# A change to a kernel

A Trainium2 kernel in Tile for eight cores. Each change is traced through the code before it is run; then its result is given, and at the end why.

## The inputs

From the reference program:

~~~python
kernel_name = 'mk_flamingo_gated_d1_seqx_r4_d28227'
~~~

The reference program's inputs, by name, type and shape, before any split over the cores:

~~~text
x: bfloat16 [32, 112, 256]
ctx_1024: bfloat16 [32, 375, 256]
mask_1xSxS2_ff0: bfloat16 [1, 112, 375]
g_xattn: bfloat16 [1]
g_ffn: bfloat16 [1]
L0_xattn_kernel_q: bfloat16 [1, 1, 256, 256]
L0_xattn_kernel_k: bfloat16 [1, 1, 256, 256]
L0_xattn_kernel_v: bfloat16 [1, 1, 256, 256]
L0_xattn_bias_q: bfloat16 [256]
L0_xattn_bias_k: bfloat16 [256]
L0_xattn_bias_v: bfloat16 [256]
L0_ffn_q_w: bfloat16 [256, 256]
L0_ffn_q_b: bfloat16 [256]
L0_ffn_k_w: bfloat16 [256, 128]
L0_ffn_k_b: bfloat16 [128]
L0_ffn_v_w: bfloat16 [256, 128]
L0_ffn_v_b: bfloat16 [128]
L0_ffn_o_w: bfloat16 [256, 256]
L0_ffn_o_b: bfloat16 [256]
L0_ffn_router_w: bfloat16 [256, 8]
L0_ffn_router_b: bfloat16 [8]
L0_ffn_w1: bfloat16 [8, 256, 512]
L0_ffn_b1: bfloat16 [8, 512]
L0_ffn_w2: bfloat16 [8, 512, 256]
L0_ffn_b2: bfloat16 [8, 256]
~~~

## The kernel

This version passes the check below. Parts that the changes do not touch are left out, as marked.

~~~python
import contextlib
import math
import concourse.bass as bass
import concourse.tile as tile
from concourse import mybir
from concourse.masks import make_identity
BF = mybir.dt.bfloat16
F32 = mybir.dt.float32
U32 = mybir.dt.uint32
I32 = mybir.dt.int32
OP = mybir.AluOpType
AF = mybir.ActivationFunctionType
AX = mybir.AxisListType
NB, S, C, D = 4, 112, 375, 256
T, KT = 3, 125
E, F = 8, 512
NWARM = 8
FILL_SLACK, FILL_STEP = 0.25, 0.11
STAG = 4.0
VP_ACT = 2
S_GROUPS = ((0, 1, 2, 3),)
T_GROUPS = ((0, 1), (2, 3))
Q_ACT = ()
QH_ACT = (0, 1, 2, 3)
HSU_POOL = ()
HS_DVE = 1
PADS = 16
class Plan:
    def __init__(self):
        self.ops, self.bank, self.ready = [], {}, {}
    def op(self, eng, dur, fn, r=(), w=(), new=(), prio=0.0):
        self.ops.append(dict(eng=eng, dur=dur, fn=fn, r=list(r), w=list(w), new=list(new), prio=prio))
    def run(self, filler=None, window=0.06, lat=0.19, self_lat=0.13):
        ops = self.ops
        last_w, readers = {}, {}
# ... lines 36 to 108 left out
        self.ops, self.ready = [], {}
        return max(done.values())
def input_shard_spec():
    b = ("core_a", "core_b", "hbm")
    return {"x": (b, None, None), "ctx_1024": (b, None, None)}
def kernel(tc, ins, outs):
    nc = tc.nc
    out = outs[0]
    ins = {k: v[:] for k, v in ins.items()}
    with contextlib.ExitStack() as es:
        cp = es.enter_context(tc.tile_pool(name="const", bufs=1))
        wk = es.enter_context(tc.tile_pool(name="work", bufs=2))
        pp = es.enter_context(tc.tile_pool(name="psum", bufs=1, space=bass.MemoryType.PSUM))
        banks = [pp.tile([128, 512], F32, tag=f"bank{i}", name=f"bank{i}") for i in range(8)]
        plan = Plan()
        def ps(name, shape, dt=F32):
            ap = banks[plan.bank[name]][:]
            ap = ap.bitcast(dt) if dt != F32 else ap
            n = math.prod(shape[1:])
            ap = ap[0 : shape[0], 0:n]
            if len(shape) == 3:
                ap = ap.rearrange("p (a b) -> p a b", a=shape[1])
            return ap
        def ct(shape, dt, name):
            return cp.tile(shape, dt, name=name, tag=name)
        x_sb = ct([S, NB, D], BF, "x_sb")
        ctx_sb = ct([KT, NB, T * D], BF, "ctx_sb")
        cmain = ins["ctx_1024"][:, 0 : 120 * T].rearrange("b (p t) d -> p b (t d)", t=T)
        ctail = ins["ctx_1024"][:, 120 * T :].rearrange("b (p t) d -> p b (t d)", t=T)
        wq = ct([128, 2, D], BF, "wq")
        wkk = ct([128, 2, D], BF, "wkk")
        wv = ct([128, 2, D], BF, "wv")
        mask_sb = ct([S, C], BF, "mask_sb")
        bq_r = ct([128, 2], BF, "bq_r")
        bk_r = ct([128, 2], BF, "bk_r")
        g_r = ct([128, 2], BF, "g_r")
        bvp = ct([128, D], BF, "bvp")
        qw_r = ct([128, 2, D], BF, "qw_r")
        kw_r = ct([128, 2, 128], BF, "kw_r")
        vw = ct([128, 2, 128], BF, "vw")
        ow = ct([128, D], BF, "ow")
        rw = ct([128, 2, E], BF, "rw")
# ... lines 151 to 158 left out
        w2v = w2[:].rearrange("p (e d) -> p e d", d=D)
        w1d = ins["L0_ffn_w1"].rearrange("e (c p) f -> p (e c) f", p=128)
        w2d = ins["L0_ffn_w2"].rearrange("e (c p) d -> p (e c) d", p=128)
        kp_view = lambda n: ins[n][0, 0].rearrange("(c p) e -> p c e", p=128)
        with nc.allow_non_contiguous_dma(reason="small bias vectors"):
            nc.sync.dma_start(out=x_sb[:], in_=ins["x"].rearrange("b s d -> s b d"))
            nc.scalar.dma_start(out=ctx_sb[0:120, 0], in_=cmain[:, 0])
            nc.sync.dma_start(out=ctx_sb[120:125], in_=ctail)
            nc.scalar.dma_start(out=wkk[:], in_=kp_view("L0_xattn_kernel_k"))
            nc.scalar.dma_start(out=wq[:], in_=kp_view("L0_xattn_kernel_q"))
            nc.sync.dma_start(out=wv[:], in_=kp_view("L0_xattn_kernel_v"))
            nc.sync.dma_start(out=bk_r[:], in_=ins["L0_xattn_bias_k"].rearrange("(c p) -> p c", p=128))
            nc.sync.dma_start(out=bq_r[:], in_=ins["L0_xattn_bias_q"].rearrange("(c p) -> p c", p=128))
            nc.vector.memset(bvp[:], 0.0)
            nc.sync.dma_start(out=bvp[0:1], in_=ins["L0_xattn_bias_v"].unsqueeze(0))
            nc.sync.dma_start(out=ctx_sb[0:120, 1], in_=cmain[:, 1])
            nc.sync.dma_start(out=mask_sb[:], in_=ins["mask_1xSxS2_ff0"][0])
            nc.sync.dma_start(out=g_r[:, 0:1], in_=ins["g_xattn"].unsqueeze(0).to_broadcast([128, 1]))
            nc.sync.dma_start(out=g_r[:, 1:2], in_=ins["g_ffn"].unsqueeze(0).to_broadcast([128, 1]))
            nc.sync.dma_start(out=qw_r[:], in_=ins["L0_ffn_q_w"].rearrange("(c p) e -> p c e", p=128))
            nc.sync.dma_start(out=kw_r[:], in_=ins["L0_ffn_k_w"].rearrange("(c p) e -> p c e", p=128))
            nc.sync.dma_start(out=vw[:], in_=ins["L0_ffn_v_w"].rearrange("(c p) e -> p c e", p=128))
            nc.sync.dma_start(out=ctx_sb[0:120, 2:4], in_=cmain[:, 2:4])
            nc.sync.dma_start(out=vb_r[:], in_=ins["L0_ffn_v_b"].rearrange("(c p) -> p c", p=128))
            nc.sync.dma_start(out=ow[:], in_=ins["L0_ffn_o_w"][0:128, :])
            nc.sync.dma_start(out=ob_r[:], in_=ins["L0_ffn_o_b"].rearrange("(c p) -> p c", p=128))
            nc.sync.dma_start(out=rw[:], in_=ins["L0_ffn_router_w"].rearrange("(c p) e -> p c e", p=128))
            nc.sync.dma_start(out=rb_r[:], in_=ins["L0_ffn_router_b"].unsqueeze(0).to_broadcast([S, E]))
        idb = ct([128, 128], BF, "idb")
        warm = ct([128, 512], BF, "warm")
        nc.vector.memset(warm[:], 0.0)
        make_identity(nc, idb[:])
        ctxT = [ct([128, 2, T, 128], BF, f"ctxT{i}") for i in range(NB)]
        mhalf = ct([S, NB], F32, "mhalf")
        nc.gpsimd.memset(mhalf[:], -0.5)
        for i in range(NB):
            nc.gpsimd.memset(ctxT[i][:, :, :, KT:128], 0.0)
        idf = ct([128, 128], F32, "idf")
        nc.vector.tensor_copy(idf[:], idb[:])
        cmat = ct([S, S + 1], F32, "cmat")
        nc.vector.tensor_scalar(cmat[:, 0:S], idf[0:S, 0:S], -1.0 / S, None, OP.add)
        nc.vector.memset(cmat[:, S : S + 1], 1.0 / S)
        onesp = ct([128, 128], BF, "onesp")
        nc.vector.memset(onesp[:], 0.0)
        nc.vector.memset(onesp[0:1], 1.0)
        onesf = ct([S, 128], BF, "onesf")
        nc.vector.memset(onesf[:], 1.0)
        wq4 = ct([128, 2, 4, 128], BF, "wq4")
        wk4 = ct([128, 2, 4, 128], BF, "wk4")
        qb4 = ct([128, 128], BF, "qb4")
        blk = ct([128, 4, S], BF, "blk")
        nc.vector.memset(wq4[:], 0.0)
        nc.vector.memset(wk4[:], 0.0)
        nc.vector.memset(qb4[:], 0.0)
        qbv = ins["L0_ffn_q_b"].rearrange("(g j k) -> j g k", g=4, j=4)
        with nc.allow_non_contiguous_dma(reason="small bias vectors"):
            for g in range(4):
                nc.sync.dma_start(out=qb4[0:4, 32 * g : 32 * g + 8], in_=qbv[:, g, 0:8])
        iota = ct([128, E], F32, "iota")
        nc.gpsimd.iota(iota[:], pattern=[[1, E]], base=0, channel_multiplier=0, allow_small_or_imprecise_dtypes=True)
        iotap = ct([128, 1], F32, "iotap")
        nc.gpsimd.iota(iotap[:], pattern=[[0, 1]], base=0, channel_multiplier=1, allow_small_or_imprecise_dtypes=True)
        mpad = [ct([S, 128], BF, f"mpad{i}") for i in range(NB)]
        mT = [ct([128, S], BF, f"mT{i}") for i in range(NB)]
        sel = ct([128, 4, 128], BF, "sel")
        sel_r = ct([128, 4], F32, "sel_r")
        nc.gpsimd.memset(sel_r[:], 0.0)
        for g in range(4):
            nc.gpsimd.affine_select(
                out=sel_r[:], in_=sel_r[:], pattern=[[-1, 4]], compare_op=OP.not_equal, fill=-1.0,
                base=-32 * g, channel_multiplier=1,
            )
        V9 = [ct([S, 16, 9], BF, f"v9_{i}") for i in range(NB)]
        Pt = [ct([S, 16 * S + PADS], BF, f"P{i}") for i in range(NB)]
        Qt = [ct([128, 4 * S + PADS], BF, f"Q{i}") for i in range(NB)]
        Kt = [ct([128, 4 * S + PADS], BF, f"K{i}") for i in range(NB)]
        sTt = [ct([128, T * S + PADS], BF, f"sT{i}") for i in range(NB)]
        mlact = [ct([128, 2 * S + PADS], BF, f"mlac{i}") for i in range(NB)]
        h1t = [ct([128, 4 * S + PADS], BF, f"h1_{i}") for i in range(NB)]
        hsct = [ct([128, 2 * S + PADS], BF, f"hsc{i}") for i in range(NB)]
        ebase = ct([S, E], F32, "ebase")
        nc.gpsimd.memset(ebase[:], math.e)
        for i in range(NB):
            nc.gpsimd.memset(sTt[i][:, T * S :], 0.0)
            nc.gpsimd.memset(hsct[i][:, 2 * S :], 0.0)
            nc.gpsimd.memset(Qt[i][:, 4 * S :], 0.0)
            nc.gpsimd.memset(Kt[i][:, 4 * S :], 0.0)
            nc.gpsimd.memset(Pt[i][:, 16 * S :], 0.0)
            nc.gpsimd.memset(mlact[i][:, 2 * S :], 0.0)
            nc.gpsimd.memset(h1t[i][:, 4 * S :], 0.0)
        nc.gpsimd.memset(b1_sb[:], 0.0)
        nc.gpsimd.memset(b2_sb[:], 0.0)
        nc.sync.dma_start(out=b1_sb[0:E], in_=ins["L0_ffn_b1"])
        nc.sync.dma_start(out=b2_sb[0:E], in_=ins["L0_ffn_b2"])
        for h in range(2):
            nc.sync.dma_start(out=w1v[:, h * 8 : h * 8 + 8], in_=w1d[:, h * 8 : h * 8 + 8])
            nc.sync.dma_start(out=w2v[:, h * 16 : h * 16 + 16], in_=w2d[:, h * 16 : h * 16 + 16])
        bq = ct([128, 2], F32, "bq")
        qb = ct([128, 4], F32, "qb")
        bk = ct([128, 2], F32, "bk")
        tg = ct([128, 2], F32, "tg")
        maskT = ct([128, T, S], F32, "maskT")
# ... lines 261 to 263 left out
        qT = ct([128, 2, NB, S], BF, "qT")
        qpT = ct([128, 2, NB, S], BF, "qpT")
        x2 = ct([S, NB, D], F32, "x2")
        hs = ct([S, NB, D], F32, "hs")
        hsu = ct([128, NB, 2, S], BF, "hsu")
        mean = ct([128, NB, 2], F32, "mean")
        mhl = ct([128, NB, 2, 2], BF, "mhl")
# ... lines 271 to 281 left out
        P, V, A, G = "PE", "DVE", "ACT", "POOL"
        op = plan.op
        plan.ready.update(
            x=3.8, ctx0=4.4, ctail=4.5, wkk=4.9, wq=5.3, wv=5.7, bk_r=5.8, bq_r=5.9, bvp=6.2, ctx1=7.1, mask=7.4, g=7.8,
            qw=8.5, kw=8.9, vw=9.2, qb4=12.0, ctx23=10.8, vb=10.9, ow=11.1, ob=11.2, rw=11.4, rb=11.7, b1=30.0, b2=30.0, w=26.0,
        )
        plan.ready.update(idb=2.3, start=0.8, cst=2.9)
        def one(f, *a, **k):
            return lambda: f(*a, **k)
        def wqcopy(c):
            nc.gpsimd.tensor_copy(
                wq4[:, c].rearrange("p j (g k) -> p g j k", k=32)[:, :, :, 0:8],
                qw_r[:, c].rearrange("p (g j k) -> p g j k", g=4, j=4)[:, :, :, 0:8],
            )
        def wkcopy(c):
            nc.gpsimd.tensor_copy(
                wk4[:, c].rearrange("p j (g k) -> p g j k", k=32)[:, :, :, 0:8],
                kw_r[:, c].rearrange("p (g j k) -> p g j k", g=4, j=4),
            )
        op(V, 0.3, lambda: nc.vector.tensor_copy(sel[:], sel_r[:].unsqueeze(2).to_broadcast([128, 4, 128])), ["cst"], ["sel"])
        for i in range(NB):
            op(V, 0.1, one(nc.vector.memset, mpad[i][:], 0.0), ["cst"], [f"mp0_{i}"])
            op(V, 0.16, one(nc.vector.memset, V9[i][:], 1.0), ["cst"], [f"v90_{i}"])
        edum = ct([1, 1], F32, "edum")
        op(A, 1.3, one(nc.scalar.activation, edum[:], mhalf[0:1, 0:1], AF.Exp), ["start"], ["etab"])
        op(V, 0.07, one(nc.vector.tensor_scalar, tg[:], g_r[:], 2.0, 80.0, OP.mult, OP.min), ["g"], ["tg0"])
        op(A, 0.1, one(nc.scalar.activation, tg[:], tg[:], AF.Exp), ["tg0", "etab"], ["tg1"])
        op(V, 0.07, one(nc.vector.tensor_scalar, tg[:], tg[:], 1.0, None, OP.add), ["tg1"], ["tg2"])
        op(V, 0.09, one(nc.vector.reciprocal, tg[:], tg[:]), ["tg2"], ["tg3"])
        op(V, 0.07, one(nc.vector.tensor_scalar, tg[:], tg[:], -2.0, 1.0, OP.mult, OP.add), ["tg3"], ["tg"])
        op(V, 0.07, one(nc.vector.tensor_scalar, bq[:], bq_r[:], 1.0 / 16, None, OP.mult), ["bq_r"], ["bq"])
        op(V, 0.07, one(nc.vector.tensor_copy, bk[:], bk_r[:]), ["bk_r"], ["bk"])
        for c in range(2):
            op(G, 0.23, one(wqcopy, c), ["qw"], [f"wq4_{c}"])
            op(G, 0.23, one(wkcopy, c), ["kw"], [f"wk4_{c}"])
        def qb_mm():
            nc.tensor.matmul(ps("pqb", [128, 4]), qb4[:], idb[:, 0:4], start=True, stop=True)
        op(P, 0.05, qb_mm, ["qb4", "idb"], new=["pqb"])
        op(V, 0.07, lambda: nc.vector.tensor_copy(qb[:], ps("pqb", [128, 4])), ["pqb"], ["qb"])
        if Q_ACT:
            op(V, 0.25, lambda: nc.vector.tensor_copy(blk[:], idb[:, 0:4].unsqueeze(2).to_broadcast([128, 4, S])), ["idb", "cst"], ["blk"])
        def mask_mm():
            p = ps("pmask", [128, T, 128], BF)
            for t in range(T):
                nc.tensor.transpose(p[0:KT, t, 0:S], mask_sb[:, bass.ds(t, KT, T)], idb[0:S, 0:S])
        op(P, 0.2, mask_mm, ["mask", "idb"], new=["pmask"])
        op(V, 0.42, lambda: nc.vector.tensor_copy(maskT[0:KT], ps("pmask", [128, T, 128], BF)[0:KT, :, 0:S]), ["pmask"], ["maskT"])
        qs = {}
        for b in range(NB):
            op(V, 0.335, one(nc.vector.bn_stats, st[:, b], x_sb[:, b]), ["x"], [f"st{b}"])
            op(V, 0.075, one(nc.vector.bn_aggr, mv[:, b], st[:, b]), [f"st{b}"], [f"mv{b}"])
        for b0, b1 in ((0, 1), (1, NB)):
            k = f"{b0}"
            op(V, 0.07, one(nc.vector.tensor_scalar, rs[:, b0:b1], mv[:, b0:b1, 1], 1e-5, None, OP.add), [f"mv{b}" for b in range(b0, b1)], ["rsa" + k])
            op(G, 0.35 + 0.16 * (b1 - b0), one(nc.gpsimd.tensor_tensor, rs[:, b0:b1], rs[:, b0:b1], mhalf[:, b0:b1], OP.pow), ["rsa" + k], ["rs" + k])
            for b in range(b0, b1):
                q = ct([S, D], BF, f"q{b}")
                op(V, 0.256, one(nc.vector.tensor_scalar, q[:], x_sb[:, b], mv[:, b, 0:1], rs[:, b : b + 1], OP.subtract, OP.mult), ["rs" + k, f"mv{b}"], [f"q{b}"])
                def qtr(b=b, q=q):
                    p = ps(f"pq{b}", [128, 2, S], BF)
                    for c in range(2):
                        nc.tensor.transpose(p[:, c], q[:, c * 128 : (c + 1) * 128], idb[0:S, 0:S])
                op(P, 0.13, qtr, [f"q{b}", "idb"], new=[f"pq{b}"])
                op(A, 0.238, lambda b=b: nc.scalar.copy(qT[:, :, b], ps(f"pq{b}", [128, 2, S], BF)), [f"pq{b}"], [f"qT{b}"])
            for e in range(2):
                nm = f"pqp{k}{e}"
                n = (b1 - b0) * S
                def qp_mm(b0=b0, b1=b1, e=e, nm=nm, n=n):
                    p = ps(nm, [128, n])
                    for c in range(2):
                        nc.tensor.matmul(
                            p, wq[:, c, e * 128 : (e + 1) * 128], qT[:, c, b0:b1].rearrange("p b s -> p (b s)"),
                            start=c == 0, stop=c == 1,
                        )
                op(P, 0.05 + 0.00105 * n, qp_mm, [f"qT{b}" for b in range(b0, b1)] + ["wq"], new=[nm])
                op(
                    A, 0.28 + 0.00083 * n,
                    lambda b0=b0, b1=b1, e=e, nm=nm, n=n: nc.scalar.activation(
                        qpT[:, e, b0:b1].rearrange("p b s -> p (b s)"), ps(nm, [128, n]), AF.Relu, bias=bq[:, e : e + 1], scale=1.0 / 16
                    ),
                    [nm, "bq"], [f"qp{b}_{e}" for b in range(b0, b1)],
                )
        def batch(b):
            pr = -STAG * b
            ctok = ["ctx0", "ctail"] if b == 0 else ["ctx1", "ctail"] if b == 1 else ["ctx23", "ctail"]
            nm = lambda k: f"{k}_{b}"
            def o(eng, dur, fn, r=(), w=(), new=()):
                op(eng, dur, fn, [x if x[0] == "=" else x for x in r], w, new, prio=pr)
            def a1():
                p = ps(nm("pc"), [128, 6, 128], BF)
                for t in range(T):
                    for c in range(2):
                        nc.tensor.transpose(
                            p[:, c * T + t, 0:KT], ctx_sb[:, b, t * D + c * 128 : t * D + (c + 1) * 128], idb[0:KT, 0:KT]
                        )
            o(P, 0.45, a1, ctok + ["idb"], new=[nm("pc")])
            o(
                V, 0.455,
                lambda: nc.vector.tensor_copy(
                    ctxT[b][:].rearrange("p c t k -> p (c t) k")[:, :, 0:KT], ps(nm("pc"), [128, 6, 128], BF)[:, :, 0:KT]
                ),
                [nm("pc")], [nm("ctxT")],
            )
            kp = ct([128, 2, T * 128], BF, nm("kpT"))
            vp = ct([128, T, D], BF, nm("vp"))
            for e in range(2):
                def a2(e=e):
                    p = ps(nm(f"pk{e}"), [128, T * 128])
                    for c in range(2):
                        nc.tensor.matmul(
                            p, wkk[:, c, e * 128 : (e + 1) * 128], ctxT[b][:, c].rearrange("p t k -> p (t k)"),
                            start=c == 0, stop=c == 1,
                        )
                o(P, 0.41, a2, [nm("ctxT"), "wkk"], new=[nm(f"pk{e}")])
                o(
                    A, 0.464,
                    lambda e=e: nc.scalar.activation(kp[:, e], ps(nm(f"pk{e}"), [128, T * 128]), AF.Relu, bias=bk[:, e : e + 1]),
                    [nm(f"pk{e}"), "bk"], [nm(f"kp{e}")],
                )
            for t in range(T):
                def a3(t=t):
                    p = ps(nm(f"pvp{t}"), [128, D])
                    nc.tensor.matmul(p, onesp[:], bvp[:], start=True, stop=False)
                    for c in range(2):
                        nc.tensor.matmul(p, ctxT[b][:, c, t], wv[:, c], start=False, stop=c == 1)
                o(P, 0.41, a3, [nm("ctxT"), "wv", "bvp"], new=[nm(f"pvp{t}")])
                if t < VP_ACT:
                    o(A, 0.264, lambda t=t: nc.scalar.activation(vp[:, t], ps(nm(f"pvp{t}"), [128, D]), AF.Relu), [nm(f"pvp{t}")], [nm(f"vp{t}")])
                else:
                    o(V, 0.331, lambda t=t: nc.vector.tensor_scalar(vp[:, t], ps(nm(f"pvp{t}"), [128, D]), 0.0, None, OP.max), [nm(f"pvp{t}")], [nm(f"vp{t}")])
            def a4():
                p = ps(nm("ps"), [128, T, S])
                for t in range(T):
                    for e in range(2):
                        nc.tensor.matmul(p[:, t], kp[:, e, t * 128 : (t + 1) * 128], qpT[:, e, b], start=e == 0, stop=e == 1)
            o(P, 0.36, a4, [nm("kp0"), nm("kp1"), f"qp{b}_0", f"qp{b}_1"], new=[nm("ps")])
            o(
                V, 0.42,
                lambda: nc.vector.scalar_tensor_tensor(
                    sTt[b][0:KT, 0 : T * S].rearrange("p (t s) -> p t s", t=T), ps(nm("ps"), [128, T, S])[0:KT], 0.0, maskT[0:KT], OP.max, OP.add
                ),
                [nm("ps"), "maskT"], [nm("sT")],
            )
            def a5():
                p = ps(nm("po"), [128, D])
                for t in range(T):
                    nc.tensor.matmul(p, sTt[b][0:KT, t * S : t * S + 128], vp[0:KT, t], start=t == 0, stop=t == T - 1)
# ... lines 429 to 443 left out
            def a6():
                p = ps(nm("ph"), [128, 2, S + 1])
                for c in range(2):
                    nc.tensor.matmul(p[:, c], hs[:, b, c * 128 : (c + 1) * 128], cmat[:], start=True, stop=True)
# ... lines 448 to 459 left out
            else:
                o(
                    V, 0.302,
                    lambda: nc.vector.tensor_tensor(hsu[:, b], ph()[:, :, 0:S], mean[:, b].unsqueeze(2).to_broadcast([128, 2, S]), OP.add),
                    [nm("ph"), nm("mean")], [nm("hsu")],
                )
            o(G, 0.125, one(nc.gpsimd.tensor_copy, mhl[:, b, :, 0], mean[:, b]), [nm("mean")], [nm("mh")])
            o(G, 0.144, one(nc.gpsimd.tensor_tensor, mhl[:, b, :, 1], mean[:, b], mhl[:, b, :, 0], OP.subtract), [nm("mean"), nm("mh")], [nm("mhl")])
            t1 = ct([S, D], F32, nm("t1"))
            o(G, 0.894, one(nc.gpsimd.tensor_scalar, t1[:], hs[:, b], tg[0:S, 1:2], None, OP.mult), [nm("hs"), "tg"], [nm("t1")])
            o(G, 0.679, one(nc.gpsimd.tensor_tensor, acc[:, b], t1[:], x2[:, b], OP.add), [nm("t1"), nm("x2")], [nm("acc")])
            def qmm():
                p = ps(nm("pQ"), [128, 4, S])
                if b in Q_ACT:
                    nc.tensor.matmul(p.rearrange("p j s -> p (j s)"), qb4[:], blk[:].rearrange("p j s -> p (j s)"), start=True, stop=False)
                for j in range(4):
                    for c in range(2):
                        nc.tensor.matmul(p[:, j], wq4[:, c, j], hsu[:, b, c], start=c == 0 and b not in Q_ACT, stop=c == 1)
            def kmm():
                p = ps(nm("pK"), [128, 4, S])
                for j in range(4):
                    for c in range(2):
                        nc.tensor.matmul(p[:, j], wk4[:, c, j], hsct[b][:, c * S : (c + 1) * S], start=c == 0, stop=c == 1)
            def vmm():
                p = ps(nm("pV"), [128, 128])
                for c in range(2):
                    nc.tensor.matmul(p, hsct[b][:, c * S : c * S + 128], vw[:, c], start=c == 0, stop=c == 1)
            o(P, 0.47, kmm, [nm("hsc"), "wk4_0", "wk4_1"], new=[nm("pK")])
            o(A, 0.424, lambda: nc.scalar.copy(Kt[b][:, 0 : 4 * S], ps(nm("pK"), [128, 4 * S])), [nm("pK")], [nm("K")])
            if b in Q_ACT:
                o(P, 0.7, qmm, [nm("hsu"), "wq4_0", "wq4_1", "qb4", "blk"], new=[nm("pQ")])
                o(A, 0.424, lambda: nc.scalar.copy(Qt[b][:, 0 : 4 * S], ps(nm("pQ"), [128, 4 * S])), [nm("pQ")], [nm("Q")])
            else:
                o(P, 0.47, qmm, [nm("hsu"), "wq4_0", "wq4_1"], new=[nm("pQ")])
                o(
                    V, 0.535,
                    lambda: nc.vector.tensor_tensor(
                        Qt[b][:, 0 : 4 * S].rearrange("p (j s) -> p j s", j=4), ps(nm("pQ"), [128, 4, S]),
                        qb[:].unsqueeze(2).to_broadcast([128, 4, S]), OP.add,
                    ),
                    [nm("pQ"), "qb"], [nm("Q")],
                )
            o(P, 0.14, vmm, [nm("hsc"), "vw"], new=[nm("pV")])
            o(A, 0.158, lambda: nc.scalar.copy(V9[b][:, :, 0:8], ps(nm("pV"), [S, 16, 8])), [nm("pV"), f"v90_{b}"], [nm("V9")])
            def vmean():
                p = ps(nm("pvm"), [128, 1])
                for i, (c, h) in enumerate(((0, 0), (0, 1), (1, 0), (1, 1))):
                    nc.tensor.matmul(p, vw[:, c], mhl[:, b, c, h : h + 1], start=i == 0, stop=i == 3)
            vm = ct([128, 1], F32, nm("vm"))
            o(P, 0.12, vmean, [nm("mhl"), "vw"], new=[nm("pvm")])
            o(V, 0.07, lambda: nc.vector.tensor_tensor(vm[:], ps(nm("pvm"), [128, 1]), vb_r[:], OP.add), [nm("pvm"), "vb"], [nm("vm")])
            o(G, 0.125, one(nc.gpsimd.tensor_copy, vmhl[:, b, 0:1], vm[:]), [nm("vm")], [nm("vmh")])
            o(G, 0.142, one(nc.gpsimd.tensor_tensor, vmhl[:, b, 1:2], vm[:], vmhl[:, b, 0:1], OP.subtract), [nm("vm"), nm("vmh")], [nm("vmhl")])
            def bmean():
                p = ps(nm("pbm"), [128, 2])
                for c in range(2):
                    for h in range(2):
                        nc.tensor.matmul(
                            p[:, c : c + 1], ow[:, c * 128 : (c + 1) * 128], vmhl[:, b, h : h + 1], start=h == 0, stop=h == 1
                        )
            o(P, 0.12, bmean, [nm("vmhl"), "ow"], new=[nm("pbm")])
            o(V, 0.071, lambda: nc.vector.tensor_tensor(bm[:, b], ps(nm("pbm"), [128, 2]), ob_r[:], OP.add), [nm("pbm"), "ob"], [nm("bm")])
            o(G, 0.125, one(nc.gpsimd.tensor_copy, bmhl[:, b, :, 0], bm[:, b]), [nm("bm")], [nm("bmh")])
            o(G, 0.144, one(nc.gpsimd.tensor_tensor, bmhl[:, b, :, 1], bm[:, b], bmhl[:, b, :, 0], OP.subtract), [nm("bm"), nm("bmh")], [nm("bmhl")])
            for gs in S_GROUPS:
                def smm(gs=gs):
                    for j in range(4):
                        for g in gs:
                            rg = slice(32 * g, 32 * g + 32)
                            nc.tensor.matmul(
                                ps(nm(f"pS{g}"), [128, 4, S])[:, j], Qt[b][rg, j * S : j * S + 128], Kt[b][rg, j * S : (j + 1) * S],
                                start=True, stop=True,
                            )
                o(P, 0.45 if len(gs) > 1 else 0.35, smm, [nm("Q"), nm("K")], new=[nm(f"pS{g}") for g in gs])
                for g in gs:
                    o(
                        V, 0.531,
                        lambda g=g: nc.vector.tensor_reduce(mpad[b][:, 32 * g : 32 * g + 4], ps(nm(f"pS{g}"), [S, 4, S]), AX.X, OP.max),
                        [nm(f"pS{g}"), f"mp0_{b}"], [nm(f"mp{g}")],
                    )
            o(
                P, 0.08, lambda: nc.tensor.transpose(ps(nm("pM"), [128, S], BF), mpad[b][:], idb[0:S, 0:S]),
                [nm(f"mp{g}") for g in range(4)] + [f"mp0_{b}", "idb"], new=[nm("pM")],
            )
            if b in QH_ACT:
                o(A, 0.28, lambda: nc.scalar.copy(mT[b][:], ps(nm("pM"), [128, S], BF)), [nm("pM")], [nm("Qh")])
            else:
                o(V, 0.15, lambda: nc.vector.tensor_copy(mT[b][:], ps(nm("pM"), [128, S], BF)), [nm("pM")], [nm("Qh")])
            for gs in T_GROUPS:
                def tmm(gs=gs):
                    for j in range(4):
                        for k in range(2):
                            for g in gs:
                                rg = slice(32 * g, 32 * g + 32)
                                p = ps(nm(f"pT{g}"), [128, 4, S])[:, j]
                                if k == 0:
                                    nc.tensor.matmul(p, Kt[b][rg, j * S : j * S + 128], Qt[b][rg, j * S : (j + 1) * S], start=True, stop=False)
                                else:
                                    nc.tensor.matmul(p, sel[rg, j], mT[b][rg], start=False, stop=True)
                o(P, 0.7, tmm, [nm("Qh"), nm("Q"), nm("K"), "sel"], new=[nm(f"pT{g}") for g in gs])
                for g in gs:
                    o(
                        A, 0.424,
                        lambda g=g: nc.scalar.activation(
                            Pt[b][:, 4 * g * S : (4 * g + 4) * S], ps(nm(f"pT{g}"), [S, 4 * S]), AF.Exp, scale=isq
                        ),
                        [nm(f"pT{g}"), "etab"], [nm(f"P{g}"), nm(f"expd{g}")],
                    )
            def avmm():
                p = ps(nm("pA"), [128, 16, 9])
                for h in range(16):
                    nc.tensor.matmul(p[:, h], Pt[b][:, h * S : h * S + 128], V9[b][:, h], start=True, stop=True)
# ... lines 572 to 583 left out
            def omm():
                p = ps(nm("pm"), [128, 2, S])
                for c in range(2):
                    nc.tensor.matmul(p[:, c], ow[:, c * 128 : (c + 1) * 128], aoT[:], start=True, stop=True)
# ... lines 588 to 592 left out
            def lmm():
                p = ps(nm("pl"), [128, E])
                for c in range(2):
                    for h in range(2):
                        nc.tensor.matmul(p, bmhl[:, b, c, h : h + 1].to_broadcast([128, 128]), rw[:, c], start=(c, h) == (0, 0), stop=False)
                for c in range(2):
                    nc.tensor.matmul(p, mc[:, c * S : c * S + 128], rw[:, c], start=False, stop=c == 1)
# ... lines 600 to 604 left out
        Z = ct([S, NB], F32, "Z")
# ... lines 606 to 619 left out
        nmore = ct([1, 2], I32, "nmore")
        def route(r0, r1, grp, late):
            n = r1 - r0
            r = slice(r0, r1)
# ... lines 624 to 626 left out
            def o(eng, dur, fn, rd=(), w=(), new=()):
                op(eng, dur, fn, [x[1:] if x[0] == "." else k + x for x in rd], [k + x for x in w], new, prio=-STAG * (r1 - 1))
            def L(*names):
                return [f"{x}_{b}" for x in names for b in bs]
# ... lines 631 to 686 left out
        def up_mm(name, b, s, w1at, oh=oh8):
            p1 = ps(name, [128, 4, S])
            for f in range(4):
                nc.tensor.matmul(
                    p1[:, f], b1_sb[:, f * 128 : (f + 1) * 128], oh[:, b, s : s + 1].to_broadcast([128, S]),
                    start=True, stop=False,
                )
                for c in range(2):
                    nc.tensor.matmul(p1[:, f], w1at(c * F + f * 128, 128), mlaT[:, b, c], start=False, stop=c == 1)
        def gelu(name, h1):
            nc.scalar.activation(h1[:, 0 : 4 * S], ps(name, [128, 4 * S]), AF.Gelu)
        def down_mm(name, b, s, h1, w2at, oh=oh8):
            p2 = ps(name, [128, D])
            nc.tensor.matmul(p2, oh[:, b, s : s + 1].to_broadcast([128, 128]), b2_sb[:], start=True, stop=False)
            for f in range(4):
                nc.tensor.matmul(p2, h1[:, f * S : f * S + 128], w2at(f * D, D), start=False, stop=f == 3)
        def comb(name, b, s, dst, cs=cs):
            nc.vector.scalar_tensor_tensor(dst, ps(name, [128, D])[0:S], cs[:, b, s : s + 1], acc[:, b], OP.mult, OP.add)
        gdum = ct([1, 1], F32, "gdum")
        at = {}
        def vload(b):
            pk = nc.tensor.value_load(pack[0:1, b : b + 1], min_val=0, max_val=63)
            at[b] = (pk % 8, pk // 8)
# ... lines 710 to 745 left out
        def filler():
            nc.tensor.matmul(banks[7][:, 0:128], warm[:, 0:128], warm[:, 0:128], start=True, stop=True)
        E_ = mybir.EngineType
# ... lines 749 to 762 left out
            def send(b):
                cc.remote_dma_broadcast_einops(every[b][:], mine[b][:], remote_sem=sems[b], repeat="R p f -> S p R f")
            def store(b):
                cc.wait_inc(sems[b], 16, acquire=[every[b][:]])
                ov = out.rearrange("(r b) s d -> s b r d", b=NB)[:, b]
                nc.sync.dma_start(out=ov[:, 0:4], in_=every[b][:, 0:4])
                nc.sync.dma_start(out=ov[:, 4:8], in_=every[b][:, 4:8])
# ... lines 770 to 782 left out
~~~

## The check

Each version is built for the chip and then run in the instruction-level simulator with its race detector on. The run must end, and the outputs must be finite and agree with the reference within bounds. A version can fail by a data race, a semaphore race, a deadlock, NaN or inf, wrong values, a read of memory that it has not written, or a refusal by the build. The simulator fills memory that was never written with NaN and refuses most reads of bytes that still belong to an earlier tile. Tile gives a tile its slot at its first write; tiles of one tag take their slots in the order in which the code first writes them, while other ready work may be reordered; a deadlock over slots is found when the kernel is built. The race detector takes semaphore waits and drains, with what follows from them, as order. Queue order serves between TensorE's matmuls and transposes, except in the row-tile case below; on another engine it does not order a compute instruction's write after an earlier compute instruction's read, whatever the distance. It also counts as data races, when nothing orders them, two engines on one PSUM bank and 32-partition quadrant, reads included; two matmuls from different row tiles of one tiling mode into one bank and quadrant; and two Pool instructions in which different Q7 cores both read or both write the same 16 partitions, the cores being counted from each operand's start partition. A wait on an engine's compute instruction covers its earlier compute instructions. Most reads of SBUF or PSUM bytes last written under another tensor's name are refused, padding included.

## Change 1, to the kernel above

~~~diff
--- before.py
+++ after.py
@@ -19,8 +19,7 @@
 STAG = 4.0
 VP_ACT = 2
 S_GROUPS = ((0, 1, 2, 3),)
-T_GROUPS = ((0, 1), (2, 3))
-Q_ACT = ()
+T_GROUPS = ((0, 1, 2, 3),)
 QH_ACT = (0, 1, 2, 3)
 HSU_POOL = ()
 HS_DVE = 1
@@ -132,9 +131,12 @@
         def ct(shape, dt, name):
             return cp.tile(shape, dt, name=name, tag=name)
         x_sb = ct([S, NB, D], BF, "x_sb")
-        ctx_sb = ct([KT, NB, T * D], BF, "ctx_sb")
-        cmain = ins["ctx_1024"][:, 0 : 120 * T].rearrange("b (p t) d -> p b (t d)", t=T)
-        ctail = ins["ctx_1024"][:, 120 * T :].rearrange("b (p t) d -> p b (t d)", t=T)
+        ctxT = [ct([128, 2, 400], BF, f"ctxT{i}") for i in range(NB)]
+        COFF = [0] * (NB - 1) + [384 - C]
+        crows = ins["ctx_1024"].rearrange("b s d -> (b s) d")
+        def load_ctx(b):
+            r0 = b * C - COFF[b]
+            nc.sync.dma_start_transpose(out=ctxT[b][:, :, 0:384], in_=crows[r0 : r0 + 384])
         wq = ct([128, 2, D], BF, "wq")
         wkk = ct([128, 2, D], BF, "wkk")
         wv = ct([128, 2, D], BF, "wv")
@@ -161,9 +163,8 @@
         w2d = ins["L0_ffn_w2"].rearrange("e (c p) d -> p (e c) d", p=128)
         kp_view = lambda n: ins[n][0, 0].rearrange("(c p) e -> p c e", p=128)
         with nc.allow_non_contiguous_dma(reason="small bias vectors"):
-            nc.sync.dma_start(out=x_sb[:], in_=ins["x"].rearrange("b s d -> s b d"))
-            nc.scalar.dma_start(out=ctx_sb[0:120, 0], in_=cmain[:, 0])
-            nc.sync.dma_start(out=ctx_sb[120:125], in_=ctail)
+            load_ctx(0)
+            nc.scalar.dma_start(out=x_sb[:], in_=ins["x"].rearrange("b s d -> s b d"))
             nc.scalar.dma_start(out=wkk[:], in_=kp_view("L0_xattn_kernel_k"))
             nc.scalar.dma_start(out=wq[:], in_=kp_view("L0_xattn_kernel_q"))
             nc.sync.dma_start(out=wv[:], in_=kp_view("L0_xattn_kernel_v"))
@@ -171,14 +172,15 @@
             nc.sync.dma_start(out=bq_r[:], in_=ins["L0_xattn_bias_q"].rearrange("(c p) -> p c", p=128))
             nc.vector.memset(bvp[:], 0.0)
             nc.sync.dma_start(out=bvp[0:1], in_=ins["L0_xattn_bias_v"].unsqueeze(0))
-            nc.sync.dma_start(out=ctx_sb[0:120, 1], in_=cmain[:, 1])
+            load_ctx(1)
             nc.sync.dma_start(out=mask_sb[:], in_=ins["mask_1xSxS2_ff0"][0])
             nc.sync.dma_start(out=g_r[:, 0:1], in_=ins["g_xattn"].unsqueeze(0).to_broadcast([128, 1]))
             nc.sync.dma_start(out=g_r[:, 1:2], in_=ins["g_ffn"].unsqueeze(0).to_broadcast([128, 1]))
             nc.sync.dma_start(out=qw_r[:], in_=ins["L0_ffn_q_w"].rearrange("(c p) e -> p c e", p=128))
             nc.sync.dma_start(out=kw_r[:], in_=ins["L0_ffn_k_w"].rearrange("(c p) e -> p c e", p=128))
             nc.sync.dma_start(out=vw[:], in_=ins["L0_ffn_v_w"].rearrange("(c p) e -> p c e", p=128))
-            nc.sync.dma_start(out=ctx_sb[0:120, 2:4], in_=cmain[:, 2:4])
+            load_ctx(2)
+            load_ctx(3)
             nc.sync.dma_start(out=vb_r[:], in_=ins["L0_ffn_v_b"].rearrange("(c p) -> p c", p=128))
             nc.sync.dma_start(out=ow[:], in_=ins["L0_ffn_o_w"][0:128, :])
             nc.sync.dma_start(out=ob_r[:], in_=ins["L0_ffn_o_b"].rearrange("(c p) -> p c", p=128))
@@ -188,11 +190,12 @@
         warm = ct([128, 512], BF, "warm")
         nc.vector.memset(warm[:], 0.0)
         make_identity(nc, idb[:])
-        ctxT = [ct([128, 2, T, 128], BF, f"ctxT{i}") for i in range(NB)]
+        kpt = [ct([128, 2, 384], BF, f"kpT{i}") for i in range(NB)]
         mhalf = ct([S, NB], F32, "mhalf")
         nc.gpsimd.memset(mhalf[:], -0.5)
         for i in range(NB):
-            nc.gpsimd.memset(ctxT[i][:, :, :, KT:128], 0.0)
+            nc.gpsimd.memset(ctxT[i][:, :, 384:400], 0.0)
+            nc.gpsimd.memset(kpt[i][:, :, C:384], 0.0)
         idf = ct([128, 128], F32, "idf")
         nc.vector.tensor_copy(idf[:], idb[:])
         cmat = ct([S, S + 1], F32, "cmat")
@@ -203,17 +206,15 @@
         nc.vector.memset(onesp[0:1], 1.0)
         onesf = ct([S, 128], BF, "onesf")
         nc.vector.memset(onesf[:], 1.0)
-        wq4 = ct([128, 2, 4, 128], BF, "wq4")
-        wk4 = ct([128, 2, 4, 128], BF, "wk4")
-        qb4 = ct([128, 128], BF, "qb4")
-        blk = ct([128, 4, S], BF, "blk")
-        nc.vector.memset(wq4[:], 0.0)
-        nc.vector.memset(wk4[:], 0.0)
-        nc.vector.memset(qb4[:], 0.0)
-        qbv = ins["L0_ffn_q_b"].rearrange("(g j k) -> j g k", g=4, j=4)
+        wq8 = ct([128, 2, 128], BF, "wq8")
+        mask4 = ct([128, 4], F32, "mask4")
+        nc.gpsimd.iota(mask4[:], pattern=[[-8, 4]], base=32, channel_multiplier=1, allow_small_or_imprecise_dtypes=True)
+        nc.gpsimd.tensor_scalar(mask4[:], mask4[:], 32.0, None, OP.mod)
+        nc.vector.tensor_scalar(mask4[:], mask4[:], 8.0, None, OP.is_lt)
+        qb_r = ct([128, 1], BF, "qb_r")
+        qb = ct([128, 1], F32, "qb")
         with nc.allow_non_contiguous_dma(reason="small bias vectors"):
-            for g in range(4):
-                nc.sync.dma_start(out=qb4[0:4, 32 * g : 32 * g + 8], in_=qbv[:, g, 0:8])
+            nc.sync.dma_start(out=qb_r[:], in_=ins["L0_ffn_q_b"].rearrange("(h d) -> h d", d=16)[:, 0:8])
         iota = ct([128, E], F32, "iota")
         nc.gpsimd.iota(iota[:], pattern=[[1, E]], base=0, channel_multiplier=0, allow_small_or_imprecise_dtypes=True)
         iotap = ct([128, 1], F32, "iotap")
@@ -231,7 +232,7 @@
         V9 = [ct([S, 16, 9], BF, f"v9_{i}") for i in range(NB)]
         Pt = [ct([S, 16 * S + PADS], BF, f"P{i}") for i in range(NB)]
         Qt = [ct([128, 4 * S + PADS], BF, f"Q{i}") for i in range(NB)]
-        Kt = [ct([128, 4 * S + PADS], BF, f"K{i}") for i in range(NB)]
+        Kt = [ct([128, S + PADS], BF, f"K{i}") for i in range(NB)]
         sTt = [ct([128, T * S + PADS], BF, f"sT{i}") for i in range(NB)]
         mlact = [ct([128, 2 * S + PADS], BF, f"mlac{i}") for i in range(NB)]
         h1t = [ct([128, 4 * S + PADS], BF, f"h1_{i}") for i in range(NB)]
@@ -242,7 +243,7 @@
             nc.gpsimd.memset(sTt[i][:, T * S :], 0.0)
             nc.gpsimd.memset(hsct[i][:, 2 * S :], 0.0)
             nc.gpsimd.memset(Qt[i][:, 4 * S :], 0.0)
-            nc.gpsimd.memset(Kt[i][:, 4 * S :], 0.0)
+            nc.gpsimd.memset(Kt[i][:, S:], 0.0)
             nc.gpsimd.memset(Pt[i][:, 16 * S :], 0.0)
             nc.gpsimd.memset(mlact[i][:, 2 * S :], 0.0)
             nc.gpsimd.memset(h1t[i][:, 4 * S :], 0.0)
@@ -254,7 +255,6 @@
             nc.sync.dma_start(out=w1v[:, h * 8 : h * 8 + 8], in_=w1d[:, h * 8 : h * 8 + 8])
             nc.sync.dma_start(out=w2v[:, h * 16 : h * 16 + 16], in_=w2d[:, h * 16 : h * 16 + 16])
         bq = ct([128, 2], F32, "bq")
-        qb = ct([128, 4], F32, "qb")
         bk = ct([128, 2], F32, "bk")
         tg = ct([128, 2], F32, "tg")
         maskT = ct([128, T, S], F32, "maskT")
@@ -282,21 +282,15 @@
         P, V, A, G = "PE", "DVE", "ACT", "POOL"
         op = plan.op
         plan.ready.update(
-            x=3.8, ctx0=4.4, ctail=4.5, wkk=4.9, wq=5.3, wv=5.7, bk_r=5.8, bq_r=5.9, bvp=6.2, ctx1=7.1, mask=7.4, g=7.8,
-            qw=8.5, kw=8.9, vw=9.2, qb4=12.0, ctx23=10.8, vb=10.9, ow=11.1, ob=11.2, rw=11.4, rb=11.7, b1=30.0, b2=30.0, w=26.0,
+            x=4.4, ctx0=4.4, wkk=4.9, wq=5.3, wv=5.7, bk_r=5.8, bq_r=5.9, bvp=6.2, ctx1=7.1, mask=7.4, g=7.8,
+            qw=8.5, kw=8.9, vw=9.2, qb_r=12.0, ctx2=10.2, ctx3=10.8, vb=10.9, ow=11.1, ob=11.2, rw=11.4, rb=11.7, b1=30.0, b2=30.0, w=26.0,
         )
         plan.ready.update(idb=2.3, start=0.8, cst=2.9)
         def one(f, *a, **k):
             return lambda: f(*a, **k)
         def wqcopy(c):
             nc.gpsimd.tensor_copy(
-                wq4[:, c].rearrange("p j (g k) -> p g j k", k=32)[:, :, :, 0:8],
-                qw_r[:, c].rearrange("p (g j k) -> p g j k", g=4, j=4)[:, :, :, 0:8],
-            )
-        def wkcopy(c):
-            nc.gpsimd.tensor_copy(
-                wk4[:, c].rearrange("p j (g k) -> p g j k", k=32)[:, :, :, 0:8],
-                kw_r[:, c].rearrange("p (g j k) -> p g j k", g=4, j=4),
+                wq8[:, c].rearrange("p (h k) -> p h k", k=8), qw_r[:, c].rearrange("p (h d) -> p h d", d=16)[:, :, 0:8]
             )
         op(V, 0.3, lambda: nc.vector.tensor_copy(sel[:], sel_r[:].unsqueeze(2).to_broadcast([128, 4, 128])), ["cst"], ["sel"])
         for i in range(NB):
@@ -312,18 +306,12 @@
         op(V, 0.07, one(nc.vector.tensor_scalar, bq[:], bq_r[:], 1.0 / 16, None, OP.mult), ["bq_r"], ["bq"])
         op(V, 0.07, one(nc.vector.tensor_copy, bk[:], bk_r[:]), ["bk_r"], ["bk"])
         for c in range(2):
-            op(G, 0.23, one(wqcopy, c), ["qw"], [f"wq4_{c}"])
-            op(G, 0.23, one(wkcopy, c), ["kw"], [f"wk4_{c}"])
-        def qb_mm():
-            nc.tensor.matmul(ps("pqb", [128, 4]), qb4[:], idb[:, 0:4], start=True, stop=True)
-        op(P, 0.05, qb_mm, ["qb4", "idb"], new=["pqb"])
-        op(V, 0.07, lambda: nc.vector.tensor_copy(qb[:], ps("pqb", [128, 4])), ["pqb"], ["qb"])
-        if Q_ACT:
-            op(V, 0.25, lambda: nc.vector.tensor_copy(blk[:], idb[:, 0:4].unsqueeze(2).to_broadcast([128, 4, S])), ["idb", "cst"], ["blk"])
+            op(G, 0.23, one(wqcopy, c), ["qw"], [f"wq8_{c}"])
+        op(V, 0.07, one(nc.vector.tensor_copy, qb[:], qb_r[:]), ["qb_r"], ["qb"])
         def mask_mm():
             p = ps("pmask", [128, T, 128], BF)
             for t in range(T):
-                nc.tensor.transpose(p[0:KT, t, 0:S], mask_sb[:, bass.ds(t, KT, T)], idb[0:S, 0:S])
+                nc.tensor.transpose(p[0:KT, t, 0:S], mask_sb[:, t * KT : (t + 1) * KT], idb[0:S, 0:S])
         op(P, 0.2, mask_mm, ["mask", "idb"], new=["pmask"])
         op(V, 0.42, lambda: nc.vector.tensor_copy(maskT[0:KT], ps("pmask", [128, T, 128], BF)[0:KT, :, 0:S]), ["pmask"], ["maskT"])
         qs = {}
@@ -363,39 +351,23 @@
                 )
         def batch(b):
             pr = -STAG * b
-            ctok = ["ctx0", "ctail"] if b == 0 else ["ctx1", "ctail"] if b == 1 else ["ctx23", "ctail"]
             nm = lambda k: f"{k}_{b}"
             def o(eng, dur, fn, r=(), w=(), new=()):
                 op(eng, dur, fn, [x if x[0] == "=" else x for x in r], w, new, prio=pr)
-            def a1():
-                p = ps(nm("pc"), [128, 6, 128], BF)
-                for t in range(T):
-                    for c in range(2):
-                        nc.tensor.transpose(
-                            p[:, c * T + t, 0:KT], ctx_sb[:, b, t * D + c * 128 : t * D + (c + 1) * 128], idb[0:KT, 0:KT]
-                        )
-            o(P, 0.45, a1, ctok + ["idb"], new=[nm("pc")])
-            o(
-                V, 0.455,
-                lambda: nc.vector.tensor_copy(
-                    ctxT[b][:].rearrange("p c t k -> p (c t) k")[:, :, 0:KT], ps(nm("pc"), [128, 6, 128], BF)[:, :, 0:KT]
-                ),
-                [nm("pc")], [nm("ctxT")],
-            )
-            kp = ct([128, 2, T * 128], BF, nm("kpT"))
+            kp, c0 = kpt[b], COFF[b]
             vp = ct([128, T, D], BF, nm("vp"))
             for e in range(2):
                 def a2(e=e):
-                    p = ps(nm(f"pk{e}"), [128, T * 128])
+                    p = ps(nm(f"pk{e}"), [128, C])
                     for c in range(2):
                         nc.tensor.matmul(
-                            p, wkk[:, c, e * 128 : (e + 1) * 128], ctxT[b][:, c].rearrange("p t k -> p (t k)"),
+                            p, wkk[:, c, e * 128 : (e + 1) * 128], ctxT[b][:, c, c0 : c0 + C],
                             start=c == 0, stop=c == 1,
                         )
-                o(P, 0.41, a2, [nm("ctxT"), "wkk"], new=[nm(f"pk{e}")])
+                o(P, 0.41, a2, [f"ctx{b}", "wkk"], new=[nm(f"pk{e}")])
                 o(
                     A, 0.464,
-                    lambda e=e: nc.scalar.activation(kp[:, e], ps(nm(f"pk{e}"), [128, T * 128]), AF.Relu, bias=bk[:, e : e + 1]),
+                    lambda e=e: nc.scalar.activation(kp[:, e, 0:C], ps(nm(f"pk{e}"), [128, C]), AF.Relu, bias=bk[:, e : e + 1]),
                     [nm(f"pk{e}"), "bk"], [nm(f"kp{e}")],
                 )
             for t in range(T):
@@ -403,8 +375,8 @@
                     p = ps(nm(f"pvp{t}"), [128, D])
                     nc.tensor.matmul(p, onesp[:], bvp[:], start=True, stop=False)
                     for c in range(2):
-                        nc.tensor.matmul(p, ctxT[b][:, c, t], wv[:, c], start=False, stop=c == 1)
-                o(P, 0.41, a3, [nm("ctxT"), "wv", "bvp"], new=[nm(f"pvp{t}")])
+                        nc.tensor.matmul(p, ctxT[b][:, c, c0 + t * KT : c0 + t * KT + 128], wv[:, c], start=False, stop=c == 1)
+                o(P, 0.41, a3, [f"ctx{b}", "wv", "bvp"], new=[nm(f"pvp{t}")])
                 if t < VP_ACT:
                     o(A, 0.264, lambda t=t: nc.scalar.activation(vp[:, t], ps(nm(f"pvp{t}"), [128, D]), AF.Relu), [nm(f"pvp{t}")], [nm(f"vp{t}")])
                 else:
@@ -413,7 +385,7 @@
                 p = ps(nm("ps"), [128, T, S])
                 for t in range(T):
                     for e in range(2):
-                        nc.tensor.matmul(p[:, t], kp[:, e, t * 128 : (t + 1) * 128], qpT[:, e, b], start=e == 0, stop=e == 1)
+                        nc.tensor.matmul(p[:, t], kp[:, e, t * KT : t * KT + 128], qpT[:, e, b], start=e == 0, stop=e == 1)
             o(P, 0.36, a4, [nm("kp0"), nm("kp1"), f"qp{b}_0", f"qp{b}_1"], new=[nm("ps")])
             o(
                 V, 0.42,
@@ -469,36 +441,28 @@
             o(G, 0.894, one(nc.gpsimd.tensor_scalar, t1[:], hs[:, b], tg[0:S, 1:2], None, OP.mult), [nm("hs"), "tg"], [nm("t1")])
             o(G, 0.679, one(nc.gpsimd.tensor_tensor, acc[:, b], t1[:], x2[:, b], OP.add), [nm("t1"), nm("x2")], [nm("acc")])
             def qmm():
-                p = ps(nm("pQ"), [128, 4, S])
-                if b in Q_ACT:
-                    nc.tensor.matmul(p.rearrange("p j s -> p (j s)"), qb4[:], blk[:].rearrange("p j s -> p (j s)"), start=True, stop=False)
-                for j in range(4):
-                    for c in range(2):
-                        nc.tensor.matmul(p[:, j], wq4[:, c, j], hsu[:, b, c], start=c == 0 and b not in Q_ACT, stop=c == 1)
+                p = ps(nm("pQ"), [128, S])
+                for c in range(2):
+                    nc.tensor.matmul(p, wq8[:, c], hsu[:, b, c], start=c == 0, stop=c == 1)
             def kmm():
-                p = ps(nm("pK"), [128, 4, S])
-                for j in range(4):
-                    for c in range(2):
-                        nc.tensor.matmul(p[:, j], wk4[:, c, j], hsct[b][:, c * S : (c + 1) * S], start=c == 0, stop=c == 1)
+                p = ps(nm("pK"), [128, S])
+                for c in range(2):
+                    nc.tensor.matmul(p, kw_r[:, c], hsct[b][:, c * S : (c + 1) * S], start=c == 0, stop=c == 1)
             def vmm():
                 p = ps(nm("pV"), [128, 128])
                 for c in range(2):
                     nc.tensor.matmul(p, hsct[b][:, c * S : c * S + 128], vw[:, c], start=c == 0, stop=c == 1)
-            o(P, 0.47, kmm, [nm("hsc"), "wk4_0", "wk4_1"], new=[nm("pK")])
-            o(A, 0.424, lambda: nc.scalar.copy(Kt[b][:, 0 : 4 * S], ps(nm("pK"), [128, 4 * S])), [nm("pK")], [nm("K")])
-            if b in Q_ACT:
-                o(P, 0.7, qmm, [nm("hsu"), "wq4_0", "wq4_1", "qb4", "blk"], new=[nm("pQ")])
-                o(A, 0.424, lambda: nc.scalar.copy(Qt[b][:, 0 : 4 * S], ps(nm("pQ"), [128, 4 * S])), [nm("pQ")], [nm("Q")])
-            else:
-                o(P, 0.47, qmm, [nm("hsu"), "wq4_0", "wq4_1"], new=[nm("pQ")])
-                o(
-                    V, 0.535,
-                    lambda: nc.vector.tensor_tensor(
-                        Qt[b][:, 0 : 4 * S].rearrange("p (j s) -> p j s", j=4), ps(nm("pQ"), [128, 4, S]),
-                        qb[:].unsqueeze(2).to_broadcast([128, 4, S]), OP.add,
-                    ),
-                    [nm("pQ"), "qb"], [nm("Q")],
-                )
+            o(P, 0.13, kmm, [nm("hsc"), "kw"], new=[nm("pK")])
+            o(A, 0.28, lambda: nc.scalar.copy(Kt[b][:, 0:S], ps(nm("pK"), [128, S])), [nm("pK")], [nm("K")])
+            o(P, 0.13, qmm, [nm("hsu"), "wq8_0", "wq8_1"], new=[nm("pQ")])
+            o(
+                V, 0.535,
+                lambda: nc.vector.scalar_tensor_tensor(
+                    Qt[b][:, 0 : 4 * S].rearrange("p (j s) -> p j s", j=4), ps(nm("pQ"), [128, S]).unsqueeze(1).to_broadcast([128, 4, S]),
+                    qb[:], mask4[:].unsqueeze(2).to_broadcast([128, 4, S]), OP.add, OP.mult,
+                ),
+                [nm("pQ"), "qb"], [nm("Q")],
+            )
             o(P, 0.14, vmm, [nm("hsc"), "vw"], new=[nm("pV")])
             o(A, 0.158, lambda: nc.scalar.copy(V9[b][:, :, 0:8], ps(nm("pV"), [S, 16, 8])), [nm("pV"), f"v90_{b}"], [nm("V9")])
             def vmean():
@@ -527,7 +491,7 @@
                         for g in gs:
                             rg = slice(32 * g, 32 * g + 32)
                             nc.tensor.matmul(
-                                ps(nm(f"pS{g}"), [128, 4, S])[:, j], Qt[b][rg, j * S : j * S + 128], Kt[b][rg, j * S : (j + 1) * S],
+                                ps(nm(f"pS{g}"), [128, 4, S])[:, j], Qt[b][rg, j * S : j * S + 128], Kt[b][rg, 0:S],
                                 start=True, stop=True,
                             )
                 o(P, 0.45 if len(gs) > 1 else 0.35, smm, [nm("Q"), nm("K")], new=[nm(f"pS{g}") for g in gs])
@@ -547,16 +511,14 @@
                 o(V, 0.15, lambda: nc.vector.tensor_copy(mT[b][:], ps(nm("pM"), [128, S], BF)), [nm("pM")], [nm("Qh")])
             for gs in T_GROUPS:
                 def tmm(gs=gs):
+                    for g in gs:
+                        rg = slice(32 * g, 32 * g + 32)
+                        nc.tensor.matmul(ps(nm(f"pT{g}"), [128, 4 * S]), Kt[b][rg, 0:128], Qt[b][rg, 0 : 4 * S], start=True, stop=False)
                     for j in range(4):
-                        for k in range(2):
-                            for g in gs:
-                                rg = slice(32 * g, 32 * g + 32)
-                                p = ps(nm(f"pT{g}"), [128, 4, S])[:, j]
-                                if k == 0:
-                                    nc.tensor.matmul(p, Kt[b][rg, j * S : j * S + 128], Qt[b][rg, j * S : (j + 1) * S], start=True, stop=False)
-                                else:
-                                    nc.tensor.matmul(p, sel[rg, j], mT[b][rg], start=False, stop=True)
-                o(P, 0.7, tmm, [nm("Qh"), nm("Q"), nm("K"), "sel"], new=[nm(f"pT{g}") for g in gs])
+                        for g in gs:
+                            rg = slice(32 * g, 32 * g + 32)
+                            nc.tensor.matmul(ps(nm(f"pT{g}"), [128, 4, S])[:, j], sel[rg, j], mT[b][rg], start=False, stop=j == 3)
+                o(P, 0.65, tmm, [nm("Qh"), nm("Q"), nm("K"), "sel"], new=[nm(f"pT{g}") for g in gs])
                 for g in gs:
                     o(
                         A, 0.424,
~~~

### Trace

**Step 1. The hunks.**
1. Constants: `T_GROUPS` becomes one group of four; `Q_ACT` is gone.
2. `ctx_sb`, `cmain`, `ctail` go. `ctxT` becomes four `[128, 2, 400]` BF tiles; `COFF = [0, 0, 0, 9]`; `load_ctx` transposes 384 rows by DMA.
3. DMAs: `load_ctx(0..3)` on sync, `x_sb` on scalar.
4. `kpt` tiles `[128, 2, 384]`; memsets of `ctxT` 384:400 and `kpt` 375:384.
5. `wq4`, `wk4`, `qb4`, `blk` go; `wq8`, `mask4`, `qb_r`, `qb` `[128, 1]` come.
6. `Kt` shrinks to `[128, S + PADS]`, with its padding memset.
7. `plan.ready` keys, `wqcopy`, the `qb` copy, and contiguous chunks in `mask_mm`.
8. `batch`: a1 goes; a2, a3, a4 index `ctxT` and `kpt` anew.
9. `qmm`, `kmm`, the Q evacuation, `smm` and `tmm` change.

**Step 2. Bounds of the context loads.** `r0 = b * C - COFF[b]`. For b=0 the rows are 0..383, for b=1 375..758, for b=2 750..1133. For b=3, 1125 - 9 = 1116 gives 1116..1499, and the input has 4 * 375 = 1500 rows. So the last load ends exactly at the end. Batch 3's own row 0 lands in column 9, which is `c0`.

**Step 3. Is the transpose legal?** Source `[384, 256]` in DRAM, destination `[128, 2, 384]` in SBUF, issued from sync. The Trainium skill asks for HWDGE, an SBUF destination, a 2-byte dtype, a multiple of 16 and 32-byte alignment. The dtype is BF on both sides, since the old HWDGE loads into a BF tile could not cast. 384 is 24 * 16, and the second block begins at 400 * 2 = 800 = 25 * 32 bytes. Block c, partition p holds feature c*128 + p, which a2 and a3 pair with `wkk[:, c]` and `wv[:, c]`; that is the natural reading of the output shape. The builder's handling of a three-dimensional output is not in the printed lines.

**Step 4. Can two transpose streams overlap?** All four printed transposes use `nc.sync`, so they are one stream; plain DMAs beside them need nothing. Remote sends come at the end, through `cc.remote_dma_broadcast_einops`, and the framework serializes transposes against them. No cycle appears, because a send depends on results derived from the transposes.

**Step 5. Who writes what a2 and a3 read?** a2 reads `c0 : c0 + 375`: 0..374 or 9..383, all from the DMA. a3 reads 128 columns from `c0 + t * 125`. For b=0: 0..127, 125..252, 250..377, all below 384. For b=3, t=2: 259..386; 384..386 come from the Pool memset of 384:400. Columns of the next batch affect only `vp` partitions 125..127, and a5 uses `vp[0:KT, t]`. The suspicion of an unwritten read closes at that memset.

**Step 6. Scores and mask.** ACT writes `kp[:, e, 0:C]`; a4 reads `t * KT : t * KT + 128`, with the last range 250..377. Columns 375..377 are zero from `nc.gpsimd.memset(kpt[i][:, :, C:384], 0.0)`. Key index is now t*125 + p. `mask_sb[:, t * KT : (t + 1) * KT]` gives the same index, and so does a3. All three moved together from the interleaved 3p + t order; the softmax side sums over keys, so their order is free. `maskT[0:KT]` and `sTt[b][0:KT]` keep padding rows out.

**Step 7. Head layout.** `wqcopy` places head h, component k at column 8h + k: source `[128, 16, 8]`, destination `[128, 16, 8]`. With h = 4g + j the row is 32g + 8j + k. `kw_r` columns were split before as `(g j k)`, hence the same row. So unreplicated K and Q agree.

**Step 8. The mask per head.** `mask4` starts as 32 + p - 8j: smallest value 8, largest 159. Modulo 32, then `is_lt` 8, yields 1 exactly where p mod 32 lies in [8j, 8j+8). p=0, j=3: 8, so 0. p=24, j=3: 32 mod 32 = 0, so 1. p=127, j=3: 135 mod 32 = 7, so 1. The values are small and exact in fp32. The Pool operands start at partition 0, so each core reads its own iota output; the Pool read after the iota and VectorE's use are both tracked. Whether Pool accepts `OP.mod` the Trainium skill does not say.

**Step 9. The bias load.** `qb_r[:]` is `[128, 1]`, while the source is `[16, 16][:, 0:8]`, so `[16, 8]`. Both have 128 elements, and row-major order puts head h, component k at partition 8h + k, the row of step 7. The shapes differ, though; the other printed plain loads have equal shapes. A builder check on shape would refuse it; no line shows such a check, and DMA itself moves element runs. The SBUF side steps partitions through dim 0, as the Trainium skill requires. This remains a risk, not a finding.

**Step 10. Q evacuation.** `scalar_tensor_tensor` reads PSUM `[128, S]` broadcast to `[128, 4, S]`, scalar `qb` in fp32, and `mask4` broadcast in SBUF. Only one tensor is in PSUM. It computes (pQ + qb) * mask and writes 448 columns; 448..463 were memset. The plan lists no token for `mask4`, but it is written before the plan is emitted and the framework tracks it.

**Step 11. smm.** The last stationary slice is 336..463, inside 464. `Kt[b][rg, 0:S]` serves all j, since foreign rows of Q are zero. Four row groups go to `pS0`..`pS3`, as before.

**Step 12. tmm.** First, for each g, `Kt[b][rg, 0:128]` (112 + 16 written) times `Qt[b][rg, 0 : 4 * S]`: N = 448, 1792 bytes, one bank. It sets bits on all 448 columns and all four quadrants. Then j=0..3 accumulate `sel` with `start=False` on columns 0..111 through 336..447. Would a later start clear the group? None follows in that bank. Only j=3 carries stop; `last_mm` has no effect by the Trainium skill. Each bank sees one row group, so row tiles meet only if two live names share a bank. All four names appear in one `new=` list, as `pS` already did; the allocator is in the partly omitted run, so its choice is not judged here.

**Step 13. Removed work.** Readers of `ctx_sb`, `wq4`, `wk4`, `qb4`, `blk` and `pqb` are removed in the printed lines. Tokens `ctx0`..`ctx3`, `kw`, `qb_r`, `wq8_0` and `wq8_1` all have producers. `[128, 375]` fp32 fits a bank. Space falls overall.

**Step 14. Weighing.** No race, unwritten byte or wrong index was found. The riskiest access is a3 for b=3, t=2, closed by the memset of 384:400. What remains is build acceptance: first the unequal shapes of `qb_r`, then `mod` on Pool and the 3-D transpose output. A pass is the forecast, with a refusal as the alternative.

Verdict before the run: it passes the check (chance of passing: 75 in 100).

### Result

The version was refused by the build.

~~~text
AssertionError: tensor_scalar on nc.gpsimd: op0=mod and op1=bypass must each be one of bypass, add, subtract, mult, max, min, is_equal, is_gt, is_ge, is_le, is_lt, the Pool engine's TENSOR_SCALAR op set (neuron-cc: NCC_IXCG966 "Instruction engine check failed (Pool)"; a bit-vector op pair is a Vector-engine-only form there, NCC_IBIR766). not_equal and the bit-vector ops run on nc.vector.tensor_scalar; divide, pow, mod and abs_max on neither engine's tensor_scalar
~~~

## Trying a fix

Steps 8 and 14 left this open: op0=mod is `OP.mod` in `nc.gpsimd.tensor_scalar` on `mask4`. Neither engine's `tensor_scalar` takes mod, so moving it fails. The repair must supply the period 32 otherwise: fold `idb` columns 32g+8j+k by max over k, then g.

~~~diff
--- before.py
+++ after.py
@@ -209,7 +209,7 @@
         wq8 = ct([128, 2, 128], BF, "wq8")
         mask4 = ct([128, 4], F32, "mask4")
-        nc.gpsimd.iota(mask4[:], pattern=[[-8, 4]], base=32, channel_multiplier=1, allow_small_or_imprecise_dtypes=True)
-        nc.gpsimd.tensor_scalar(mask4[:], mask4[:], 32.0, None, OP.mod)
-        nc.vector.tensor_scalar(mask4[:], mask4[:], 8.0, None, OP.is_lt)
+        mask16 = ct([128, 16], F32, "mask16")
+        nc.vector.tensor_reduce(mask16[:], idb[:].rearrange("p (h k) -> p h k", k=8), AX.X, OP.max)
+        nc.vector.tensor_reduce(mask4[:], mask16[:].rearrange("p (g j) -> p j g", j=4), AX.X, OP.max)
         qb_r = ct([128, 1], BF, "qb_r")
         qb = ct([128, 1], F32, "qb")
~~~

Both reductions use the printed form `tensor_reduce` with `AX.X` and `OP.max`, and no modulo remains. Row p has its one in block p // 8 = 4g + j, so `mask4[p, j]` is 1 exactly for the wanted head. The new tile adds 64 bytes per partition, beside large savings. The unequal shapes in the `qb_r` load come after the refused line and may now show; that weighs most. Chance of passing: 72 in 100.

The patched version passed the check.

The run confirms that the build accepts the two VectorE reductions and that the version built with them passes, the `qb_r` load with its unequal shapes included; the patched version was not run on a chip. The patch cures the fault: the mask comes from `idb` without a modulo, with the same values. It gives up only the iota form of the mask, and every other part of the change stays. The printed lines show no second place to mend.

## Why change 1 failed

The deciding rule is the one in the message: `tensor_scalar` takes only the operations of its engine's set, and the build checks this for each instruction. The set has no modulo on Pool or on VectorE. Before the change no `tensor_scalar` in the printed lines needed one, because the `j` blocks of `wq4` and `wk4`, with their zeroed gaps, kept the heads apart; the mask replaced that layout and brought the operation in.

On a chip. The build refuses this version, so no program exists and nothing reaches a chip.

The trace in hindsight. Step 8 met the deciding line and left open whether Pool accepts `OP.mod`. Its arithmetic for the mask is right, but the legality of the operation on that engine was not settled, and step 14 still forecast a pass, ranking `mod` second behind the shape of `qb_r`. In the printed lines `mod` was a new operation for `nc.gpsimd.tensor_scalar`: the surviving Pool call for `t1` uses `OP.mult`. That marks the operation as unproven; it does not by itself prove a refusal, which rests on the build's operation list.

Step 9's shape worry proved harmless: the patched version keeps the `qb_r` load as it was and passes. The same holds for the 3-D transpose output of step 3. Step 6 names a "softmax side" that the printed lines for these scores do not have: they pass through `OP.max` and `OP.add` into `sTt`, which a5 reads directly. Its conclusion stands, because a5 sums over the keys. Step 14's finding of no race, unwritten byte or wrong index does not cover an illegal operation, so it gave little ground for 75.

To carry over. When a change adds a `tensor_scalar` on Pool or VectorE with an operation not yet shown to pass there, check it against that engine's operation list; here `mod` is on neither engine's, while a periodic 0/1 mask can be folded from the identity with two VectorE max reductions.
